# A change to a kernel

A Trainium2 kernel in raw Bass. Each change is traced through the code before it is run; then its result is given, and at the end why.

## The inputs

From the reference program:

~~~python
kernel_name = 'mk_conv_attn_hybrid_d4_conv_nchw128_5daa79'
~~~

The reference program's inputs, by name, type and shape:

~~~text
x: float32 [4, 128, 48, 48]
L0_conv_ln1_g: float32 [128]
L0_conv_ln1_b: float32 [128]
L0_conv_in_proj_w: float32 [512, 128]
L0_conv_conv_w: float32 [256, 1, 3, 3]
L0_conv_conv_b: float32 [256]
L0_conv_x_proj_w: float32 [4, 40, 256]
L0_conv_dt_w: float32 [4, 256, 8]
L0_conv_dt_b: float32 [4, 256]
L0_conv_A_logs: float32 [4, 256, 16]
L0_conv_Ds: float32 [4, 256]
L0_conv_outn_g: float32 [256]
L0_conv_outn_b: float32 [256]
L0_conv_out_proj_w: float32 [128, 256]
L1_conv_w_off: float32 [27, 128, 3, 3]
L1_conv_b_off: float32 [27]
L1_conv_weight: float32 [128, 128, 3, 3]
L1_conv_gamma: float32 [128]
L1_conv_beta: float32 [128]
L1_conv_run_mean: float32 [128]
L1_conv_run_var: float32 [128]
L2_attn_tok_W: float32 [128, 128]
L2_attn_tok_b: float32 [128]
L2_attn_ln1_g: float32 [8, 128]
L2_attn_ln1_b: float32 [8, 128]
L2_attn_Wq: float32 [8, 128, 128]
L2_attn_bq: float32 [8, 128]
L2_attn_Wk: float32 [8, 128, 128]
L2_attn_bk: float32 [8, 128]
L2_attn_Wv: float32 [8, 128, 128]
L2_attn_bv: float32 [8, 128]
L2_attn_Wo: float32 [8, 128, 128]
L2_attn_bo: float32 [8, 128]
L2_attn_ln2_g: float32 [8, 128]
L2_attn_ln2_b: float32 [8, 128]
L2_attn_W1: float32 [8, 128, 512]
L2_attn_b1: float32 [8, 512]
L2_attn_W2: float32 [8, 512, 128]
L2_attn_b2: float32 [8, 128]
L2_attn_proj: float32 [8, 44, 16]
L2_attn_enc_lin_W: float32 [128, 10]
L2_attn_enc_lin_b: float32 [10]
L2_attn_dec_lin_W: float32 [10, 128]
L2_attn_dec_lin_b: float32 [128]
L2_ffn_gate_w: float32 [64, 128]
L2_ffn_gate_b: float32 [64]
L2_ffn_weight1: float32 [64, 129, 512]
L2_ffn_weight2: float32 [64, 513, 128]
L3_attn_qkv_w: float32 [384, 128]
L3_attn_qkv_b: float32 [384]
L3_attn_out_w: float32 [128, 128]
L3_attn_out_b: float32 [128]
L3_ffn_gate_w: float32 [64, 128]
L3_ffn_gate_b: float32 [64]
L3_ffn_weight1: float32 [64, 129, 512]
L3_ffn_weight2: float32 [64, 513, 128]
~~~

## The kernel

This version passes the check below. Parts that the changes do not touch are left out, as marked.

~~~python
import numpy as np
import concourse.bass as bass
from concourse import mybir
from contextlib import ExitStack
F32 = mybir.dt.float32
BF16 = mybir.dt.bfloat16
I32 = mybir.dt.int32
U32 = mybir.dt.uint32
ALU = mybir.AluOpType
ACT = mybir.ActivationFunctionType
AX = mybir.AxisListType
TABLE = "natural_log_exp_and_others"
B, C, HH, WW = 4, 128, 48, 48
L = HH * WW
T = B * L
CH = 384
class Phase:
# ... lines 18 to 22 left out
    def ps(self, name, shape, dt=F32):
        return self.ctx.enter_context(self.nc.psum_tensor(f"{self.name}_{name}", shape, dt))
# ... lines 25 to 28 left out
    def put(self, kind, *key):
        self.total[kind] = self.total.get(kind, 0) + 1
        self.rank[kind, key] = self.total[kind]
        self.order.append((kind, key))
# ... lines 33 to 39 left out
    def __init__(self, ph, cost, hop=.2):
        self.ph, self.cost, self.hop = ph, cost, hop
# ... lines 42 to 44 left out
        return (kind, key) in self.ready
    def put(self, kind, *key, us=None):
        self.ph.put(kind, *key)
        engine, usual = self.cost[kind]
        self.free[engine] = max(self.now[0], self.free[engine]) + (usual if us is None else us)
        self.now[0] = self.ready[kind, key] = self.free[engine] + self.hop
# ... lines 51 to 82 left out
def layer0(nc, A, X, K):
    ph = Phase(nc, "a")
    S, upto = ph.sem, ph.upto
    N, CS, BP = 16, 480, 256
    CHUNK = [(c * CS, min(CS, L - c * CS)) for c in range(5)]
    ident = K["ident"]
    sz_dram = nc.dram_tensor("a_sz", (B, 128, 2, L), F32, kind="Internal").ap()
# ... lines 90 to 110 left out
    XC = ph.sb("XC", [128, 2, 2, L])
    Y = ph.sb("Y", [128, 2, L])
# ... lines 113 to 130 left out
    pA = ph.ps("pA", [128, 3, 512])
    pC = ph.ps("pC", [128, 512])
    pY = ph.ps("pY", [128, 2, 512])
    pM = ph.ps("pM", [128, 2, 512])
# ... lines 135 to 141 left out
    def xs(b, c):
        return X[:, b * L + CHUNK[c][0]:b * L + CHUNK[c][0] + CHUNK[c][1]]
# ... lines 144 to 165 left out
    banks, freed, bank = [((), k) for k in range(8)], {}, {}
# ... lines 167 to 345 left out
    for g in range(G):
        u, n = divmod(g, N)
# ... lines 348 to 390 left out
    conv_no = {key: k for k, key in enumerate(conv_ends)}
# ... lines 392 to 399 left out
    def piece(c):
        return slice(piece_of(c) * BP, piece_of(c) * BP + BP)
    def wait_lent(eng, place):
        for name, value in lent[place]:
            eng.wait_ge(S(name), value)
    with nc.Block() as block:
        @block.sync
        def _(sy):
# ... lines 408 to 411 left out
            for b in range(1, B):
                sy.dma_start(X[:, b * L:(b + 1) * L], A["x"][b]).then_inc(S("rest"), 16)
            for kind, key in ph.order:
# ... lines 415 to 419 left out
                elif kind == "b_centre":
# ... lines 421 to 427 left out
                    sy.dma_start(szi, sz_dram[b, :, :, piece(k)]).then_inc(S("szi"), 16)
# ... lines 429 to 433 left out
                elif kind == "b_load":
                    p = key[0]
                    u, n = divmod(2 * p, N)
# ... lines 437 to 443 left out
        def _(pe):
# ... lines 445 to 455 left out
            for kind, key in ph.order:
# ... lines 457 to 491 left out
                elif kind == "b_centre":
                    k = key[0]
                    p = wait_bank(kind, key)
                    y = [Y[:, j, piece(k)] for j in range(2)]
# ... lines 496 to 546 left out
                elif kind == "c_spread":
                    g = key[0]
                    u, n = divmod(g, N)
# ... lines 550 to 557 left out
                elif kind == "add":
                    g = key[0]
                    u, n = divmod(g, N)
# ... lines 561 to 581 left out
        def _(v):
# ... lines 583 to 613 left out
            for kind, key in ph.order:
# ... lines 615 to 637 left out
                elif kind == "b_res":
                    k = key[0]
                    x = X[:, k // 9 * L:(k // 9 + 1) * L][:, piece(k)]
# ... lines 641 to 661 left out
        def _(s):
# ... lines 663 to 666 left out
            for kind, key in ph.order:
# ... lines 668 to 733 left out
                elif kind == "px_second":
# ... lines 735 to 740 left out
                    s.activation(stk[0:32, u % 2, 0:z], p[0:32, 0:z], ACT.Copy).then_inc(S("px_high"), 1)
# ... lines 742 to 744 left out
                    s.activation(fb[0:104, 0:z], p[0:104, 0:z], ACT.Copy).then_inc(S("dts"), 1)
                elif kind in ("px_mid", "px_low"):
# ... lines 747 to 749 left out
                    if kind == "px_mid":
                        s.wait_ge(S("px_less1"), u + 1)
                        s.activation(stk[32:64, u % 2, 0:z], p[32:64, 0:z], ACT.Copy).then_inc(S(kind), 1)
                    else:
                        s.wait_ge(S("px_less2"), u + 1)
                        s.activation(stk[64:96, u % 2, 0:z], p[64:96, 0:z], ACT.Copy).then_inc(S(kind), 1)
# ... lines 756 to 787 left out
                elif kind == "dbu":
                    g = key[0]
                    u, n = divmod(g, N)
# ... lines 791 to 793 left out
                    if u % 5:
                        s.wait_ge(S("carry"), g - N + 1)
                        s.activation(at, carry[:, :, n], ACT.Copy).then_inc(S("joined"), 1)
                    else:
                        s.activation(at, ident[:, 0:2], ACT.Copy, scale=0.0).then_inc(S("joined"), 1)
                elif kind == "exp":
                    g = key[0]
                    u, n = divmod(g, N)
# ... lines 802 to 805 left out
                    for h in ((0, 1), (1, 0))[g % 2]:
# ... lines 807 to 810 left out
                            s.wait_ge(S("scan"), g - 1)
                        else:
                            wait_lent(s, 2 + k)
                        if g % (5 * N) < 2 and not (d and h):
                            at = 511 if d else 0 if h else 511 - CS
                            s.activation(pA[:, k, at:at + 1], K["one"], ACT.Copy, scale=0.0).then_inc(S("parted"), 1)
                        at = (1 - d if h else 512 - d - z)
                        s.activation(pA[:, k, at:at + z], delta[:, u % 2, h, 0:z], ACT.Exp,
                                     scale=al[:, o + 2 * d, h, n:n + 1]).then_inc(S(kind), 1)
                elif kind == "carry":
                    g = key[0]
                    u, n = divmod(g, N)
                    s.wait_ge(S("scan"), g + 1)
                    if g >= N:
                        s.wait_ge(S("joined"), g + 1)
                    s.activation(carry[:, :, n], edge(H[:, g % NH, :], g, True), ACT.Copy).then_inc(S(kind), 1)
                elif kind == "y_out":
                    u = key[0]
                    b, o, d, ck = units[u]
                    at, z = CHUNK[ck]
                    s.wait_ge(S("add"), N * (u + 1))
                    if b and u % UB < 5:
                        s.wait_ge(S("b_centre"), 9 * (b - 1) + -(-(at + z) // BP))
                    for h in range(2):
                        s.activation(view(Y[:, h, :], o, ck), flat(pY[:, h, 0:z]), ACT.Copy).then_inc(S(kind), 1)
        @block.gpsimd
        def _(g):
            g.memset(xpad[:, :, :, :], 0.0).then_inc(S("padded"), 1)
            for kind, key in ph.order:
                if kind == "si_min":
                    out = silu_buf(*key)
                    g.wait_ge(S("si_exp"), upto("si_exp", *key))
                    g.tensor_scalar(out, out, 1.0, 1e18, ALU.add, ALU.min).then_inc(S(kind), 1)
                elif kind == "b_norm":
                    k = key[0]
                    g.wait_ge(S("b_norm"), k + 1)
                    g.wait_ge(S("szi"), 16 * (k + 1))
                    g.tensor_tensor(t1, t1, szi, ALU.mult).then_inc(S("b_gate"), 1)
                elif kind == "sp_ln":
                    u, h = key
                    z, k = CHUNK[units[u][3]][1], 2 * u + h
                    g.wait_ge(S("sp_round"), k + 1)
                    g.tensor_tensor(sp[:, 1, 0:z], sp[:, 0, 0:z], sp[:, 1, 0:z], ALU.subtract).then_inc(S("sp_rest"), 1)
                elif kind == "du":
                    u, h = key
                    b, o, d, ck = units[u]
                    z, k = CHUNK[ck][1], 2 * u + h
                    dl, rest = delta[:, u % 2, h, 0:z], du[:, u % 2, h, 0:z]
                    g.wait_ge(S("sp_ln"), k + 1)
                    g.wait_ge(S("sp_rest"), k + 1)
                    g.tensor_tensor(dl, dl, sp[:, 1, 0:z], ALU.add).then_inc(S("sp_added"), 1)
                    g.wait_ge(S("sp_added"), k + 1)
                    g.wait_ge(S("sp_max"), k + 1)
                    g.tensor_tensor(dl, dl, rest, ALU.add).then_inc(S("delta"), 1)
                    g.wait_ge(S("delta"), k + 1)
                    g.tensor_tensor(flat(rest), flat(dl), view(XC[:, b % 2, h, :], o, ck), ALU.mult).then_inc(S(kind), 1)
                elif kind == "dbu":
                    i = key[0]
                    u, n = divmod(i, N)
                    z, p = size(i), i // 2
                    if i >= ND:
                        g.wait_ge(S("scan"), i - ND + 1)
                    g.wait_ge(S(f"b_loaded{p % NB}"), 16 * (p // NB + 1))
                    if n == 0:
                        g.wait_ge(S("du"), 2 * u + 2)
                    g.tensor_tensor(inner(dBu[:, i % ND, :], i), du[:, u % 2, :, 0:z],
                                    Bs[:, p % NB, i % 2, 0:z].unsqueeze(1).broadcast_to([128, 2, z]),
                                    ALU.mult).then_inc(S(kind), 1)
    ph.close()
def layer1(nc, A, X, K):
    ph = Phase(nc, "b")
    S, upto = ph.sem, ph.upto
    NT, NG = L // 128, 5
    ident = K["ident"]
    tab = [nc.dram_tensor(f"b_tab{b}", (49 * 49, 512), F32, kind="Internal").ap() for b in range(B)]
    tv = [t.rearrange("(y x) (q c) -> y x q c", y=49, q=4) for t in tab]
    w_off = ph.sb("w_off", [128, 9, 32])
    w_c = ph.sb("w_c", [128, 9, 128])
    col = ph.sb("col", [128, 4])
    boff = ph.sb("boff", [128, 1])
    base = ph.sb("base", [128, 2, NT * 9])
    zero = ph.sb("zero", [49, 256])
    xpad = ph.sb("xpad", [128, 50, 50])
    TT = ph.sb("TT", [48, 48, 128])
    off = ph.sb("off", [128, 2, CH])
    gath = ph.sb("gath", [128, NG, 9, 512])
    smp = ph.sb("smp", [128, 2, 9, 128])
    wt = ph.sb("wt", [128, 10, NT * 9])
    ti = ph.sb("ti", [128, NT * 9], I32)
    idx = ph.sb("idx", [128, 2, NT * 9], U32)
    wq = ph.sb("wq", [128, 2, NT * 9, 4])
    bn = ph.sb("bn", [128, 3])
    pW = ph.ps("pW", [128, 512])
    pH = ph.ps("pH", [128, 2, 512])
    pS = ph.ps("pS", [128, 2, 512])
    half = pH[:, :, :].rearrange("p k c -> p (k c)")[:, 0:768].rearrange("p (t c) -> p t c", t=3)
    pO = ph.ps("pO", [128, 512])
    pF = ph.ps("pF", [128, 512])
    pQ = ph.ps("pQ", [128, 512])
    turned = ((pQ[:, 0:384].rearrange("p (t k n) -> p k t n", t=3, k=4), 0, 4),
              (pF[:, 0:192].rearrange("p (t k n) -> p k t n", t=3, k=2), 4, 2))
    def tiled(x, c, k):
        return x[:, c * 27:(c + k) * 27].rearrange("p (k t n) -> p k t n", k=k, t=3)
    def pieces(b):
        return ([("rows", b, r4) for r4 in range(12)] + [("pad", b)] + [("offset", b, r, t) for r in range(2) for t in (2, 5, 8)] +
                [("weights", b, part) for part in range(4)])
    first = pieces(0)
    for piece in [first[12]] + first[0:6] + first[13:16] + first[6:12] + first[16:]:
        ph.put(*piece)
    ph.put("weigh", 0, 0)
# ... lines 921 to 931 stand in the diff
    ring = [(kind, key) for kind, key in ph.order if kind in ("rows", "turn")]
    place = {piece: u % 2 for u, piece in enumerate(ring)}
    def wait_ring(eng, kind, key):
        u = ring.index((kind, key))
# ... lines 936 to 941 stand in the diff
        @block.sync
        def _(sy):
            sy.wait_ge(S("zero"), 1)
            for b in range(B):
                sy.dma_start(tv[b][0, :, 0:2, :].rearrange("x q c -> x (q c)"), zero[:, :]).then_inc(S("edge"), 16)
                sy.dma_start(tv[b][48, :, 2:4, :].rearrange("x q c -> x (q c)"), zero[:, :]).then_inc(S("edge"), 16)
                for dst in (tv[b][1:49, 0, 0, :], tv[b][0:48, 0, 2, :], tv[b][1:49, 48, 1, :], tv[b][0:48, 48, 3, :]):
                    sy.dma_start(dst, zero[0:48, 0:128]).then_inc(S("edge"), 16)
            for b in range(B):
                for part in range(2):
                    y = slice(24 * part, 24 * part + 24)
                    sy.wait_ge(S("rows_out"), 12 * b + 6 * part + 6)
                    for dy in range(2):
                        for dx in range(2):
                            sy.dma_start(tv[b][1 - dy + y.start:1 - dy + y.stop, 1 - dx:49 - dx, 2 * dy + dx, :]
                                         .rearrange("y x c -> x y c"), TT[:, y, :]).then_inc(S("table"), 16)
        @block.gpsimd
        def _(g):
            g.wait_ge(S("edge"), 16 * 6 * B)
            for b in range(B):
                g.wait_ge(S("index"), b + 1)
                g.wait_ge(S("table"), 128 * (b + 1))
                for j in range(NT):
                    n = b * NT + j
                    for t in range(9):
                        if n >= NG and t % 4 == 0:
                            g.wait_ge(S("turned"), 3 * (n - NG) + t // 4 + 1)
                        g.indirect_dma_start(
                            out=gath[:, n % NG, t, :], out_offset=None, in_=tab[b],
                            in_offset=bass.IndirectOffsetOnAxis(ap=idx[:, b % 2, j * 9 + t:j * 9 + t + 1], axis=0)
                        ).then_inc(S(f"gather{n % NG}_{t // 3}"), 16)
        @block.tensor
        def _(pe):
            pe.wait_ge(S("load"), 80)
            for kind, key in ph.order:
                if kind == "rows":
                    b, r4 = key
                    wait_ring(pe, kind, key)
                    for r in range(4):
                        c0 = b * L + (r4 * 4 + r) * 48
                        m = pe.transpose(pS[0:48, place[kind, key], r * 128:(r + 1) * 128], X[:, c0:c0 + 48], ident)
                    m.then_inc(S("rows"), 1)
                elif kind == "offset":
                    b, r, t_end = key
                    u = 2 * b + r
                    if r == 0 and t_end == 2:
                        pe.wait_ge(S("padded"), b + 1)
                        if b:
                            pe.wait_ge(S("places"), b)
                            pe.wait_ge(S("mask_exp"), 2 * b)
                    if u and t_end == 2:
                        pe.wait_ge(S("offset_out"), u)
                    for t in range(t_end - 2, t_end + 1):
                        dy, dx = t // 3, t % 3
                        for k in range(4 if r == 0 else 2):
                            y = 8 * (4 * r + k) + dy
                            m = pe.matmul(pF[32 * k:32 * k + 32, 0:CH].rearrange("p (a b) -> p a b", b=48), w_off[:, t, :],
                                          xpad[:, y:y + 8, dx:dx + 48], start=t == 0, stop=t == 8, skip_group_check=True)
                    if t_end == 8:
                        m.then_inc(S("offset"), 1)
                elif kind == "weights" and key[1] == 0:
                    b = key[0]
                    pe.wait_ge(S("offset_out"), 2 * b + 2)
                    if b:
                        pe.wait_ge(S("mask_exp"), 2 * b)
                    for t in range(3):
                        ts = slice(t * 128, t * 128 + 128)
                        pe.transpose(pQ[:, ts], off[:, 0, ts], ident)
                        m = pe.transpose(pF[:, t * 64:t * 64 + 64], off[0:64, 1, ts], ident[0:64, 0:64])
                    m.then_inc(S("offset_turned"), 1)
                elif kind == "turn":
                    b, j, t_end = key
                    n = b * NT + j
# ... lines 1015 to 1017 left out
                    for t in range(4 * (t_end // 4), t_end + 1):
                        for q in range(2):
                            m = pe.matmul(pS[:, place[kind, key], (t % 4) * 128:(t % 4 + 1) * 128],
                                          gath[:, n % NG, t, q * 128:(q + 1) * 128], ident, start=q == 0, stop=q == 1,
                                          skip_group_check=True)
                    m.then_inc(S("turned"), 1)
                elif kind == "conv":
                    b, j = key
                    n = b * NT + j
                    pe.wait_ge(S("turn_out"), 3 * n + 3)
                    if n:
                        pe.wait_ge(S("conv_out"), n)
                    for t in range(9):
                        m = pe.matmul(pO[:, 0:128], w_c[:, t, :], smp[:, n % 2, t, :], start=t == 0, stop=t == 8,
                                      skip_group_check=True)
                    m.then_inc(S("conv"), 1)
        @block.vector
        def _(v):
            steps = 0
            def chained(ins):
                nonlocal steps
                steps += 1
                ins.then_inc(S("chain"), 1)
                v.wait_ge(S("chain"), steps)
            v.memset(zero[:, :], 0.0).then_inc(S("zero"), 1)
            v.memset(xpad[:, :, :], 0.0).then_inc(S("pad_zero"), 1)
            v.wait_ge(S("load"), 80)
            v.wait_ge(S("bn_root"), 1)
            chained(v.reciprocal(bn[:, 0:1], bn[:, 0:1]))
            chained(v.tensor_tensor(bn[:, 0:1], bn[:, 0:1], col[:, 0:1], ALU.mult))
            chained(v.tensor_tensor(bn[:, 1:2], bn[:, 0:1], col[:, 2:3], ALU.mult))
            v.tensor_tensor(bn[:, 2:3], col[:, 1:2], bn[:, 1:2], ALU.subtract).then_inc(S("bn"), 1)
            for kind, key in ph.order:
                if kind == "weights":
                    b, part = key
                    bb = b % 2
                    w = [wt[:, n, :] for n in range(10)]
                    if part == 0:
                        v.wait_ge(S("offset_turned"), b + 1)
                        for a in range(2):
                            for p, c, k in turned:
                                chained(v.tensor_tensor(tiled(w[a], c, k), tiled(base[:, a, :], c, k),
                                                        p[:, :, :, 9 * a:9 * a + 9], ALU.add))
                        v.sem_inc(S("places"), 1)
                    if part == 3:
                        v.wait_ge(S("mask_exp"), 2 * b + 2)
                        chained(v.tensor_scalar(w[9], w[9], 1.0, None, ALU.add))
                        chained(v.reciprocal(w[9], w[9]))
                    for a in {1: (0,), 2: (1,)}.get(part, ()):
                        p, f, c_, hi, lo = w[a], w[2 + a], w[4], w[5 + a], w[7 + a]
                        chained(v.tensor_scalar(p, p, -3.0, 51.0, ALU.max, ALU.min))
                        chained(v.tensor_copy(ti[:, :], p))
                        chained(v.tensor_copy(f, ti[:, :]))
                        chained(v.tensor_tensor(c_, f, p, ALU.is_gt))
                        chained(v.tensor_tensor(f, f, c_, ALU.subtract))
                        chained(v.tensor_tensor(p, p, f, ALU.subtract))
                        chained(v.tensor_scalar(hi, f, -1.0, None, ALU.is_ge))
                        chained(v.scalar_tensor_tensor(out=hi, in0=f, scalar=47.0, in1=hi, op0=ALU.is_le, op1=ALU.mult))
                        chained(v.tensor_scalar(f, f, -1.0, 47.0, ALU.max, ALU.min))
                        chained(v.tensor_tensor(lo, hi, p, ALU.mult))
                        chained(v.tensor_tensor(hi, hi, lo, ALU.subtract))
                    if part < 3:
                        continue
                    chained(v.tensor_tensor(w[6], w[6], w[9], ALU.mult))
                    chained(v.tensor_tensor(w[8], w[8], w[9], ALU.mult))
                    for q in range(4):
                        chained(v.tensor_tensor(wq[:, bb, :, q], w[5 + 2 * (q // 2)], w[6 + 2 * (q % 2)], ALU.mult))
                    chained(v.tensor_scalar(w[4], w[2], 49.0, 50.0, ALU.mult, ALU.add))
                    if b >= 2:
                        for k in range(3):
                            wait_gathered(v, (b - 1) * NT - 1, k)
                    v.tensor_tensor(idx[:, bb, :], w[4], w[3], ALU.add).then_inc(S("index"), 1)
                elif kind == "sample":
                    b, j = key
# ... lines 1092 to 1098 stand in the diff
                                               w.unsqueeze(3).broadcast_to([128, 3, 2, 128]), ALU.mult)
                    v.wait_ge(S("weights_out"), n + 1)
                    for k in range(3):
                        wait_gathered(v, n, k)
                        weigh(k, 1, g[:, 3 * k:3 * k + 3, 256:512]).then_inc(S("far"), 1)
                        if n or k:
                            v.wait_ge(S("halved"), 3 * n + k)
                        weigh(k, 0, half).then_inc(S("near"), 1)
                        v.wait_ge(S("far"), 3 * n + k + 1)
                        v.wait_ge(S("near"), 3 * n + k + 1)
                        v.tensor_tensor(g[:, 3 * k:3 * k + 3, 0:256], half, g[:, 3 * k:3 * k + 3, 256:512],
                                        ALU.add).then_inc(S("halved"), 1)
        @block.scalar
        def _(s):
            for dst, src in ((w_off[:, :, :], A["b_off"]), (w_c[:, :, :], A["b_w"]), (col[:, :], A["b_col"]),
                             (boff[:, :], A["b_boff"]), (base[:, :, :], A["b_base"])):
                s.dma_start(dst, src).then_inc(S("load"), 16)
            s.wait_ge(S("load"), 80)
            s.activation(bn[:, 0:1], col[:, 3:4], ACT.Sqrt, bias=K["eps5"]).then_inc(S("bn_root"), 1)
            s.preload_act_table_set(TABLE)
            for kind, key in ph.order:
                if kind == "rows":
                    b, r4 = key
                    u = 12 * b + r4
                    s.wait_ge(S("rows"), u + 1)
                    if b and r4 == 0:
                        s.wait_ge(S("table"), 128 * b)
                    s.activation(TT[:, r4 * 4:r4 * 4 + 4, :], pS[0:48, place[kind, key], :].rearrange("p (r c) -> p r c", r=4),
                                 ACT.Copy).then_inc(S("rows_out"), 1)
                elif kind == "pad":
                    b = key[0]
                    if b:
                        s.wait_ge(S("offset"), 2 * b)
                    else:
                        s.wait_ge(S("pad_zero"), 1)
                    s.activation(xpad[:, 1:49, 1:49], X[:, b * L:(b + 1) * L].rearrange("p (a b) -> p a b", b=48),
                                 ACT.Copy).then_inc(S("padded"), 1)
                elif kind == "offset" and key[2] == 8:
                    b, r, _ = key
                    z = 128 if r == 0 else 64
                    s.wait_ge(S("offset"), 2 * b + r + 1)
                    if b and r == 0:
                        s.wait_ge(S("offset_turned"), b)
                    s.activation(off[0:z, r, :], pF[0:z, 0:CH], ACT.Identity, bias=boff[0:z, :]).then_inc(S("offset_out"), 1)
                elif kind == "weights" and key[1] == 0:
                    b = key[0]
                    s.wait_ge(S("places"), b + 1)
                    for p, c, k in turned:
                        s.activation(tiled(wt[:, 9, :], c, k), p[:, :, :, 18:27], ACT.Exp, scale=-1.0).then_inc(S("mask_exp"), 1)
                elif kind == "weigh":
# ... lines 1149 to 1157 stand in the diff
                    n, u = b * NT + j, upto("turn", *key) - 1
                    t0, nt = 4 * (t_end // 4), t_end % 4 + 1
                    s.wait_ge(S("turned"), u + 1)
                    if n >= 2 and t_end == 3:
                        s.wait_ge(S("conv"), n - 1)
                    s.activation(smp[:, n % 2, t0:t0 + nt, :], pS[:, place[kind, key], 0:nt * 128].rearrange("p (t c) -> p t c", c=128),
                                 ACT.Copy).then_inc(S("turn_out"), 1)
                elif kind == "conv":
                    b, j = key
                    n = b * NT + j
                    c0 = b * L + j * 128
                    s.wait_ge(S("conv"), n + 1)
                    if n == 0:
                        s.wait_ge(S("bn"), 1)
                    s.activation(X[:, c0:c0 + 128], pO[:, 0:128], ACT.Relu, scale=bn[:, 0:1],
                                 bias=bn[:, 2:3]).then_inc(S("conv_out"), 1)
            s.wait_ge(S("conv_out"), B * NT)
    ph.close()
def layer2a(nc, A, X, K):
    ph = Phase(nc, "c")
    S, upto = ph.sem, ph.upto
    EPS, STEPS, WC = 1e-4, 8 * B, 1624
    ident = K["ident"]
    scr = nc.dram_tensor("c_scr", (B, 128, L), F32, kind="Internal").ap()
    sincos = ph.sb("sincos", [128, 2, L])
    kon = ph.sb("kon", [128, 2, 88])
    d2 = ph.sb("d2", [128, 8])
    hm = ph.sb("hm", [128, 3, 128])
    eps = ph.sb("eps", [128, 2, 88])
    ones = ph.sb("ones", [128, 32])
    nones = ph.sb("nones", [24, 128])
    misc = ph.sb("misc", [128, 128 + 10 + 10 + 2 + 1])
    tokw = ph.sb("tokw", [128, 128 + 10 + 2])
    decw = ph.sb("decw", [10, 128])
    W = ph.sb("W", [128, 2, WC + 13])
    be = ph.sb("be", [128, 2, 9])
    KF = ph.sb("KF", [128, 6, 4, 6, 44])
    V = ph.sb("V", [128, 2, 18, 128])
    Q = ph.sb("Q", [128, 2, L])
    U = ph.sb("U", [128, 4, CH])
    G = ph.sb("G", [128, 2, 4, CH])
    KS = ph.sb("KS", [128, 4, 264])
    VS = ph.sb("VS", [128, 3, 128])
    MX = ph.sb("MX", [128, 6, 24])
    dg = ph.sb("dg", [128, 2, 24])
    mx2 = ph.sb("mx2", [128, 24])
    mxs = ph.sb("mxs", [24, 25])
    npk = ph.sb("npk", [128, 8])
    cT = ph.sb("cT", [128, 2, 88])
    bs = ph.sb("bs", [128, 2, 2])
    CT = ph.sb("CT", [128, 2, 256])
    sr = ph.sb("sr", [128, 2, CH])
    un = ph.sb("un", [128, 2, CH])
    t1 = ph.sb("t1", [128, 2, CH])
    t2 = ph.sb("t2", [128, 2, CH])
    t3 = ph.sb("t3", [128, 2, CH])
    Mz = ph.sb("Mz", [128, 2, 3, 128])
    Mt = ph.sb("Mt", [128, 2, CH])
    qsq = ph.sb("qsq", [128, 2, CH])
    QFT = ph.sb("QFT", [128, 2, 4, CH])
    inv = ph.sb("inv", [128, 2, CH])
    P = ph.ps("P", [128, 8, 512])
    MATES = [row ^ 1 for row in range(32)]
    mask, sel = kon[:, 0, :], kon[:, 1, :]
    turn, turn0, mean0 = hm[:, 0, :], hm[:, 1, :], hm[:, 2, :]
    pos = G[:, :, :, :].rearrange("p a j c -> p (a j c)")
    spare = KF[:, :, :, :, :].rearrange("p c i g m -> p (c i g m)")
    def xs(n, c):
        return X[:, n % B * L + c * CH:n % B * L + (c + 1) * CH]
# ... lines 1227 to 1237 left out
    COST = {"cen": ("PE", .65), "sq": ("ACT", .51), "var": ("PE", .65), "rs": ("ACT", 1.15), "un": ("DVE", .57),
# ... lines 1239 to 1243 left out
            "k_sum": ("POOL", 1.03), "q_sum": ("POOL", 1.0), "k2": ("ACT", .52), "q2": ("POOL", .87),
# ... lines 1245 to 1256 left out
    rank, banks, kept, freed, bank, jobs = [0], [(0.0, j, ()) for j in range(8)], [False, False], {}, {}, []
    def emitted(kind, *key):
        return (kind, key) in ready
    def put(kind, *key):
        ph.put(kind, *key)
        engine, us = COST[kind]
        free[engine] = max(now[0], free[engine]) + us
        now[0] = ready[kind, key] = free[engine] + HOP
# ... lines 1265 to 1305 left out
        _, bank[kind, key], freed[kind, key] = first
# ... lines 1307 to 1310 left out
    def take_four(kind, *key, exp=False):
# ... lines 1312 to 1314 left out
        half = max((h for h in range(2) if not kept[h]), key=lambda h: sum(x[1] // 4 == h for x in banks))
        kept[half] = True
        while True:
            mine = [x for x in banks if x[1] // 4 == half]
# ... lines 1319 to 1327 left out
        bank[kind, key], freed[kind, key] = 4 * half, sum((x[2] for x in mine), ())
        put(kind, *key)
    def give_four(taker, kind, *key):
        half = bank[taker] // 4
        kept[half] = False
        for j in range(4):
            banks.append((ready[kind, key], 4 * half + j, ((kind, upto(kind, *key)),)))
    last, before = {}, {}
# ... lines 1336 to 1345 left out
    def ln(what, n, c):
        slot = ln_slot(what, n, c)
        before[what, n, c] = last.get(slot)
# ... lines 1349 to 1360 left out
        if what == "b" and 6 * n + c >= 4:
            for j in range(4):
                yield from until("up", *divmod(6 * n + c - 4, 6), j)
# ... lines 1364 to 1457 left out
    def weigh(n):
# ... lines 1459 to 1505 left out
    def queries(n, c):
        yield from until("q_sum", n, c)
        put("q2", n, c)
# ... lines 1509 to 1616 left out
        for key in args:
# ... lines 1618 to 1636 left out
    run((0, chain(token, (0, 4), *mine(0, 1, B))), (0, chain(token, (0, 5), *mine(1, 1, B))),
        (0, then(*(job for n in range(STEPS) for job in (weigh(n), context(n))))),
# ... lines 1639 to 1643 left out
    def half(kind, *key):
        return P[:, bank[kind, key]:bank[kind, key] + 4, :]
    def heads(kind, *key):
        return half(kind, *key)[:, :, 0:264].rearrange("p i (g m) -> p i g m", m=44)
    def diag(kind, *key):
        return half(kind, *key)[:, 0, 264:288]
# ... lines 1650 to 1659 left out
        return max(upto(kind, n, c) for c in range(6))
# ... lines 1661 to 1669 left out
    with nc.Block() as block:
        @block.sync
        def _(sy):
            sy.dma_start(W[:, 0, :], A["c_W"][0]).then_inc(S("weights0"), 16)
            sy.dma_start(pos[:, 0:L], A["c_pe"]).then_inc(S("pos"), 16)
            for b in range(B):
                sy.dma_start(scr[b], X[:, b * L:(b + 1) * L]).then_inc(S(f"saved{b}"), 16)
# ... lines 1677 to 1683 left out
            for b in range(2):
                sy.dma_start(spare[:, b * L:(b + 1) * L], scr[b]).then_inc(S("back0"), 16)
# ... lines 1686 to 1689 left out
        def _(pe):
# ... lines 1691 to 1701 left out
            for kind, key in ph.order:
                if kind == "p_mm":
# ... lines 1704 to 1711 left out
                    mm(p[:, 14:16], turn, w[:, WC + 11:WC + 13]).then_inc(S(kind), 1)
                elif kind == "p_turn":
# ... lines 1714 to 1717 left out
                    if j == 0:
                        mm(p[:, 0:384], turn0, w[:, 0:384])
                        m = mm(p[:, 384:512], w[:, 384:512], turn)
                    elif j == 1:
                        m = mm(p[:, 0:512], turn0, w[:, 512:1024])
                    else:
                        for k in range(4):
                            m = mm(p[:, k * 128:(k + 1) * 128], w[:, 1024 + k * 128:1152 + k * 128], turn)
# ... lines 1726 to 1732 left out
                elif kind == "tw":
                    p = wait_bank(kind, key)
                    mm(p[:, 0:128], misc[:, 0:128], turn)
                    mm(p[:, 128:138], turn, misc[:, 128:138])
                    mm(p[:, 138:140], turn, misc[:, 148:150])
                    mm(p[0:10, 140:268], misc[:, 138:148], turn).then_inc(S(kind), 1)
# ... lines 1739 to 1769 left out
                elif kind == "kf":
# ... lines 1771 to 1774 left out
                    p = half(kind, n, c)
# ... lines 1776 to 1793 left out
                elif kind == "ctx":
# ... lines 1795 to 1800 left out
                    if c < 6:
                        for t in range(3):
                            j = 3 * c + t
                            for i, r in enumerate(rows):
                                m = mm(p[r, 0:88], V[:, n % 2, j, r],
                                       KF[:, c, i, 2 * t:2 * t + 2, :].rearrange("p h m -> p (h m)"), j == 0, False)
                    else:
# ... lines 1808 to 1812 left out
                        for t in range(3):
                            for i, r in enumerate(rows):
# ... lines 1815 to 1825 left out
                elif kind == "qd":
# ... lines 1827 to 1830 left out
                    p = half(kind, n, c)
# ... lines 1832 to 1836 left out
                    pe.wait_ge(S("q2"), upto("q2", n, c))
# ... lines 1838 to 1847 left out
                elif kind == "qft":
# ... lines 1849 to 1852 left out
                    p = half(kind, n, c)
                    rows = [slice(32 * i, 32 * i + 32) for i in range(4)]
                    for i, r in enumerate(rows):
                        mm(p[0:88, i, 0:CH], wsl(n, 1536, 88)[r, :], Q[r, n % 2, cs(c)], True, False)
                    pe.wait_ge(S("mt_out"), upto("mt_out", n, c))
                    for i, r in enumerate(rows):
# ... lines 1859 to 1876 left out
                elif kind == "up":
# ... lines 1878 to 1884 left out
                    mm(half("up", n, c // 2 * 2, 0)[:, j, 0:CH], wsl(n, 512 + j * 128, 128), U[:, (6 * n + c) % 4, :]).then_inc(S(kind), 1)
# ... lines 1886 to 1902 left out
                elif kind == "fin_mm":
# ... lines 1904 to 1906 left out
                    mm(p[:, 0:CH], turn, xs(b, c)).then_inc(S(kind), 1)
        @block.vector
        def _(v):
# ... lines 1910 to 1916 left out
            for kind, key in ph.order:
# ... lines 1918 to 1932 left out
                elif kind == "un":
# ... lines 1934 to 1936 left out
                    prev = before[key]
                    if what == "b":
                        if 6 * n + c >= 4:
                            v.wait_ge(S("up"), ups(*divmod(6 * n + c - 4, 6)))
# ... lines 1941 to 2066 left out
                elif kind == "fin":
# ... lines 2068 to 2070 left out
                    kept = spare[:, b * L:(b + 1) * L] if b < 2 else Q[:, b - 2, :]
# ... lines 2072 to 2074 left out
        def _(s):
# ... lines 2076 to 2082 left out
            for kind, key in ph.order:
                if kind == "sq":
# ... lines 2085 to 2091 left out
                    if before[key]:
                        s.wait_ge(S("un"), upto("un", *before[key]))
                    s.activation(ln_buffers(*key)[0], at("cen", key)[:, 0:CH] if what == "t" else xs(n, c),
                                 ACT.Square).then_inc(S(kind), 1)
                elif kind == "p_out":
# ... lines 2097 to 2099 left out
                    s.activation(W[:, i % 2, a0:a0 + z], at("p_turn", key)[:, 0:z], ACT.Copy).then_inc(S(kind), 1)
# ... lines 2101 to 2106 left out
                elif kind == "v_out":
# ... lines 2108 to 2112 left out
                    s.activation(V[:, n % 2, 3 * c:3 * c + 3, :], at("v", key)[:, 0:CH].rearrange("p (t n) -> p t n", t=3),
                                 ACT.Copy).then_inc(S(kind), 1)
# ... lines 2115 to 2118 left out
                elif kind == "kf_out":
# ... lines 2120 to 2127 left out
                    s.activation(d24, diag("kf", n, c).rearrange("p (t i h) -> p i t h", t=3, i=4), ACT.Copy).then_inc(S("kf_diag"), 1)
                    s.activation(KF[:, c, :, :, :], heads("kf", n, c), ACT.Copy).then_inc(S(kind), 1)
# ... lines 2130 to 2137 left out
                elif kind == "ctx_out":
# ... lines 2139 to 2142 left out
                    s.activation(CT[0:88, n % 2, :], at("ctx_turn", key)[0:88, 0:256], ACT.Copy).then_inc(S(kind), 1)
                elif kind == "mt_out":
# ... lines 2145 to 2149 left out
                    s.activation(Mt[:, c % 2, :], at("mt", key)[:, 0:CH], ACT.Copy).then_inc(S(kind), 1)
                elif kind == "q_exp":
# ... lines 2152 to 2156 left out
                    s.activation(QFT[0:88, c % 2, :, :], half("qft", n, c)[0:88, :, 0:CH], ACT.Exp).then_inc(S(kind), 1)
# ... lines 2158 to 2168 left out
                elif kind == "gelu":
# ... lines 2170 to 2177 left out
                    s.activation(G[:, c % 2, j, :], half("up", n, c // 2 * 2, 0)[:, j, 0:CH], ACT.Gelu, bias=bias(n, 3 + j)
# ... lines 2179 to 2196 left out
        def _(g):
            for kind, key in ph.order:
# ... lines 2199 to 2237 left out
                elif kind == "q2":
# ... lines 2239 to 2248 left out
def experts(nc, A, X, K, name):
    ph = Phase(nc, name)
    S = ph.sem
    E, GE, NB = 64, 4, 4
    NG = E // GE
# ... lines 2254 to 2260 left out
    LG = ph.sb("LG", [128, 2, L])
    R = ph.sb("R", [128, L])
    P = ph.sb("P", [128, 2, L])
# ... lines 2264 to 2271 left out
    orow = R[:, 0:NG * 128].rearrange("p (n o) -> p n o", o=128)
# ... lines 2273 to 2277 left out
    bank = [ph.ps(f"bank{n}", [128, 512]) for n in range(8)]
# ... lines 2279 to 2292 left out
    for q in range(5):
        ph.put("turn", 0, q)
# ... lines 2295 to 2297 left out
    for q in range(5):
        ph.put("turn", 1, q)
# ... lines 2300 to 2302 left out
    for n in range(NG):
        ph.put("flip", n)
        if n + 1 < NG:
# ... lines 2306 to 2311 left out
    ph.put("down", NG - 1)
    for m in range(12, NG):
# ... lines 2314 to 2318 left out
    def xs(b, c):
        return X[:, b * L + c * CH:b * L + (c + 1) * CH]
    with nc.Block() as block:
        @block.sync
        def _(sy):
            for n in range(NG):
# ... lines 2325 to 2332 left out
        def _(pe):
            def mm(out, lhsT, rhs, start=True, stop=True):
                return pe.matmul(out, lhsT, rhs, start=start, stop=stop, skip_group_check=True)
            for kind, key in ph.order:
# ... lines 2337 to 2363 left out
                elif kind == "turn":
# ... lines 2365 to 2415 left out
                elif kind == "collect":
# ... lines 2417 to 2419 left out
                    for pr in range(2):
                        m = mm(bank[4 + pr][:, 0:128], rows[:, pr, 60 - 4 * n:188 - 4 * n], orow[:, n, :], n == 0,
                               n == NG - 1)
# ... lines 2423 to 2434 left out
        def _(v):
            v.memset(H[:, :, :, :, :], 0.0).then_inc(S("h_zero"), 1)
            for kind, key in ph.order:
# ... lines 2438 to 2506 left out
                elif kind == "mix":
                    v.wait_ge(S("collected"), NG)
# ... lines 2509 to 2516 left out
        def _(s):
# ... lines 2518 to 2523 left out
            for kind, key in ph.order:
# ... lines 2525 to 2553 left out
                elif kind == "turn":
# ... lines 2555 to 2558 left out
                    s.activation(PT[:, pr, 4 * q:4 * q + z, :],
                                 bank[k % 4][:, 0:z * 128].rearrange("p (t n) -> p t n", n=128),
                                 ACT.Copy).then_inc(S("turn_out"), 1)
# ... lines 2562 to 2570 left out
def attention(nc, A, X, K):
    ph = Phase(nc, "e")
    S, upto = ph.sem, ph.upto
    SCALE = float(1.0 / np.sqrt(32))
    NT, QB, NP, NR, SLACK = L // 128, 512, 12, 4, 2
# ... lines 2576 to 2581 left out
    Q = ph.sb("Q", [128, 2, L])
    Kt = ph.sb("K", [128, 2, L])
    V = ph.sb("V", [128, 2, NT, 128])
# ... lines 2585 to 2591 left out
    slot = [ph.ps(f"slot{n}", [128, 2, QB]) for n in range(3)]
    pO = ph.ps("pO", [128, QB])
    pZ = ph.ps("pZ", [128, QB])
    blocks = [(b, j) for b in range(B) for j in range(5)]
    def width(j):
        return min(QB, L - j * QB)
# ... lines 2598 to 2609 left out
    now, put, aside, until, spawn = line.now, line.put, line.aside, line.until, line.spawn
    pairs, freed, place, wanted = [(0.0, k, ()) for k in range(3)], {}, {}, [0]
    def take(kind, *key, us=None):
# ... lines 2613 to 2622 left out
        _, place[kind, key], freed[kind, key] = first
        put(kind, *key, us=us)
    def give(taker, *pieces):
        pairs.append((max(line.ready[piece] for piece in pieces), place[taker],
# ... lines 2627 to 2629 left out
    def scores(n, t):
# ... lines 2631 to 2651 left out
        for hp in range(2):
            _, place["score", (n, t, hp)], freed["score", (n, t, hp)] = pairs.pop(0)
# ... lines 2654 to 2664 left out
    def main():
        for n, (b, j) in enumerate(blocks):
            for t in range(tiles(j)[-1] + 1):
                yield from scores(n, t)
    def outputs():
        for n, (b, j) in enumerate(blocks):
# ... lines 2671 to 2721 left out
    def extra(kind, *key):
        if kind == "ln":
            b, g = key
            if gno(b, g) >= 2:
                yield from until("v", *divmod(gno(b, g) - 2, 5))
            yield from take("ln", *key)
            spawn(normed(*key))
        elif kind == "qk":
            yield from until("xn", *key)
            if key[0] >= 2:
                stuck[0] = True
                yield from until("score", 5 * (key[0] - 1) - 1, NT - 1)
                yield from until("av", 5 * (key[0] - 1) - 1, NT - 1)
# ... lines 2735 to 2796 left out
    for n, (b, j) in enumerate(blocks[1:], 1):
# ... lines 2798 to 2801 left out
        for k, piece in enumerate(ahead):
            todo.insert((k + 1) * (len(todo) + k) // (len(ahead) + 1), piece)
        plan += todo + [("neg", n)]
    done, stuck = [0], [False]
    tile_at = [(n, t) for n, (b, j) in enumerate(blocks) for t in range(tiles(j)[-1] + 1)]
    tile_no = {key: k for k, key in enumerate(tile_at)}
# ... lines 2808 to 2820 left out
    def group(b, g):
        return slice(b * L + g * QB, b * L + g * QB + width(g))
# ... lines 2823 to 2826 left out
    with nc.Block() as block:
        @block.tensor
        def _(pe):
            def mm(out, lhsT, rhs, start=True, stop=True):
                return pe.matmul(out, lhsT, rhs, start=start, stop=stop, skip_group_check=True)
            def wait_slot(kind, key):
                for name, value in freed[kind, key]:
                    pe.wait_ge(S(name), value)
                return slot[place[kind, key]]
# ... lines 2836 to 2838 left out
            for kind, key in ph.order:
# ... lines 2840 to 2843 left out
                elif kind == "var":
# ... lines 2845 to 2847 left out
                    mm(slot[place["ln", key]][:, 1, 0:width(g)], K["j128"], sqr[:, k % 2, 0:width(g)]
# ... lines 2849 to 2936 left out
        def _(v):
# ... lines 2938 to 2945 left out
            for kind, key in ph.order:
                if kind == "xn":
# ... lines 2948 to 2950 left out
                    if k >= 2:
                        v.wait_ge(S("v"), upto("v", *divmod(k - 2, 5)))
                        v.wait_ge(S("k"), upto("qk", *divmod(k - 2, 5)))
                    v.tensor_tensor(xn[:, k % 2, 0:width(g)], slot[place["ln", key]][:, 0, 0:width(g)],
                                    sqr[:, k % 2, 0:width(g)], ALU.mult).then_inc(S(kind), 1)
                elif kind == "k_out":
                    b, g = key
                    v.wait_ge(S("k"), upto("qk", b, g))
                    if b >= 2 and g == 0:
                        v.wait_ge(S("score"), 2 * upto("score", 5 * (b - 1) - 1, NT - 1))
                    v.tensor_scalar(Kt[:, b % 2, g * QB:g * QB + width(g)], slot[place["qk", key]][:, 1, 0:width(g)],
                                    w[:, 513:514], None, ALU.add).then_inc(S(kind), 1)
                elif kind == "most_out":
# ... lines 2964 to 2967 left out
                    sl = slot[place["most", key]]
# ... lines 2969 to 2985 left out
                elif kind == "masked":
                    n, t, hp = key
                    sl = slot[place["score", key]]
# ... lines 2989 to 3001 left out
                elif kind == "residual":
# ... lines 3003 to 3006 left out
                    v.scalar_tensor_tensor(out=x, in0=slot[place["proj", key]][:, 0, 0:width(j)], scalar=bias[:, :], in1=x,
# ... lines 3008 to 3010 left out
        def _(s):
# ... lines 3012 to 3015 left out
            for kind, key in ph.order:
                if kind == "square":
# ... lines 3018 to 3020 left out
                    if k >= 2:
                        s.wait_ge(S("xn"), upto("xn", *divmod(k - 2, 5)))
                    s.activation(sqr[:, k % 2, 0:width(g)], slot[place["ln", key]][:, 0, 0:width(g)],
                                 ACT.Square).then_inc(S(kind), 1)
                elif kind == "rstd":
# ... lines 3026 to 3028 left out
                    s.activation(r, slot[place["ln", key]][:, 1, 0:width(g)], ACT.Ln,
# ... lines 3030 to 3032 left out
                elif kind == "q_out":
                    b, g = key
                    s.wait_ge(S("q"), upto("qk", b, g))
                    if b >= 2 and g == 0:
                        s.wait_ge(S("score"), 2 * upto("score", 5 * (b - 1) - 1, NT - 1))
                    s.activation(Q[:, b % 2, g * QB:g * QB + width(g)], slot[place["qk", key]][:, 0, 0:width(g)],
                                 ACT.Identity, bias=w[:, 512:513]).then_inc(S(kind), 1)
                elif kind == "v_out":
# ... lines 3041 to 3043 left out
                    if b >= 2 and g == 0:
                        s.wait_ge(S("av"), upto("av", 5 * (b - 1) - 1, NT - 1))
                    s.activation(V[:, b % 2, 4 * g:4 * g + z, :],
                                 slot[place["v", key]][:, 0, 0:z * 128].rearrange("p (t n) -> p t n", n=128),
                                 ACT.Copy).then_inc(S(kind), 1)
                elif kind == "neg_out":
# ... lines 3050 to 3054 left out
                    s.activation(neg[:, n % NR, 0:width(j)], slot[place["neg", key]][:, 0, 0:width(j)], ACT.Copy,
                                 scale=-1.0).then_inc(S(kind), 1)
                elif kind == "exp":
# ... lines 3058 to 3071 left out
                    s.activation(P[:, pbuf(n, t, hp), :, 0:z], slot[place["score", key]][:, :, 0:z], ACT.Exp,
# ... lines 3073 to 3098 left out
def program(nc, A, out, only="abcdef"):
    with ExitStack() as held:
# ... lines 3101 to 3106 left out
        with nc.Block() as block:
            @block.sync
            def _(sy):
                sy.dma_start(cst[:, 0, :], A["ident"]).then_inc(loaded, 16)
                sy.dma_start(X[:, 0:L], A["x"][0]).then_inc(loaded, 16)
# ... lines 3112 to 3124 left out
        with nc.Block() as block:
            @block.sync
            def _(sy):
                for b in range(B):
                    sy.dma_start(out[b], X[:, b * L:(b + 1) * L]).then_inc(stored, 16)
                sy.wait_ge(stored, 16 * B)
def layout(i):
# ... lines 3132 to 3134 left out
    a["x"] = asc(i["x"].reshape(B, C, L))
# ... lines 3136 to 3158 left out
    pos = np.arange(L).reshape(18, 128).T[:, :, None]
# ... lines 3160 to 3162 left out
    pos = np.arange(L, dtype=f)
# ... lines 3164 to 3211 left out
def kernel(**inputs):
# ... lines 3213 to 3220 left out
    out = nc.dram_tensor("out_0", (B, C, L), F32, kind="ExternalOutput").ap()
# ... lines 3222 to 3224 left out
~~~

## The check

Each version is built for the chip and then run in the instruction-level simulator with its race detector on. The run must end, and the outputs must be finite and agree with the reference within bounds. A version can fail by a data race, a semaphore race, a deadlock, NaN or inf, wrong values, a read of memory that it has not written, or a refusal by the build. The simulator fills memory that was never written with NaN and refuses most reads of bytes that still belong to an earlier tile.

## Change 1, to the kernel above

~~~diff
--- before.py
+++ after.py
@@ -921,11 +921,11 @@
     for b in range(B):
         ahead = pieces(b + 1) if b + 1 < B else []
         for j in range(NT):
+            if b * NT + j + 1 < B * NT:
+                ph.put("weigh", *divmod(b * NT + j + 1, NT))
             ph.put("sample", b, j)
             for piece in ahead[j:12:12] + ahead[12 + j:13 + j]:
                 ph.put(*piece)
-            if b * NT + j + 1 < B * NT:
-                ph.put("weigh", *divmod(b * NT + j + 1, NT))
             for t in (3, 7, 8):
                 ph.put("turn", b, j, t)
             ph.put("conv", b, j)
@@ -936,6 +936,8 @@
         if u >= 2:
             before, its = ring[u - 2]
             eng.wait_ge(S(before + "_out"), upto(before, *its))
+    def corner(n):
+        return pW[:, n % 2 * 64:n % 2 * 64 + 36]
     def wait_gathered(eng, n, k):
         eng.wait_ge(S(f"gather{n % NG}_{k}"), 16 * 3 * (n // NG + 1))
     with nc.Block() as block:
@@ -1092,7 +1094,7 @@
                     n = b * NT + j
                     g = gath[:, n % NG, :, :]
                     def weigh(k, q2, out):
-                        w = pW[:, 0:36].rearrange("p (t q) -> p t q", q=4)[:, 3 * k:3 * k + 3, 2 * q2:2 * q2 + 2]
+                        w = corner(n).rearrange("p (t q) -> p t q", q=4)[:, 3 * k:3 * k + 3, 2 * q2:2 * q2 + 2]
                         return v.tensor_tensor(out.rearrange("p t (q c) -> p t q c", q=2),
                                                g[:, 3 * k:3 * k + 3, 256 * q2:256 * q2 + 256]
                                                .rearrange("p t (q c) -> p t q c", q=2),
@@ -1149,9 +1151,9 @@
                     b, j = key
                     n = b * NT + j
                     s.wait_ge(S("index"), b + 1)
-                    if n:
-                        s.wait_ge(S("near"), 3 * n)
-                    s.activation(pW[:, 0:36], wq[:, b % 2, j * 9:(j + 1) * 9, :].rearrange("p t q -> p (t q)"),
+                    if n >= 2:
+                        s.wait_ge(S("near"), 3 * (n - 1))
+                    s.activation(corner(n), wq[:, b % 2, j * 9:(j + 1) * 9, :].rearrange("p t q -> p (t q)"),
                                  ACT.Copy).then_inc(S("weights_out"), 1)
                 elif kind == "turn":
                     b, j, t_end = key
~~~

### Trace

1. The hunks in order.
 - Hunk 1: `ph.put("weigh", ...n+1)` moves from after `sample n` and the `ahead` pieces to before `sample n`. This touches the order of pieces on the queues.
 - Hunk 2: new `corner(n)`, columns 0..35 (even n) or 64..99 (odd n) of `pW`.
 - Hunk 3: VectorE's `weigh` in `sample` reads `corner(n)` in place of `pW[:, 0:36]`.
 - Hunk 4: ScalarE writes `corner(n)`, and its wait loosens from `near >= 3n` to, for n >= 2, `near >= 3(n-1)`.

2. Hunk 1, deadlock question: can ScalarE's `weigh n+1` wait on something later in its own queue?
 - It needs `index >= b+1` and `near >= 3n`, that is, all of sample n-1.
 - First trip: `weigh(0,0)` and then `weigh(0,1)` need only `index >= 1`, from `weights (0,3)`, which was put earlier.
 - Middle, n=5: `weigh 6` needs near 15, from samples 0..4, all earlier in VectorE's order.
 - Batch edge, b=0 j=17: `weigh(1,0)` needs `index >= 2`. `ahead` has 12+1+6+4 = 23 pieces, and index 22 is put at j=10, so it precedes.
 - Last: at n=71 the guard `72 < 72` is false and no extra piece is put.
 - No cycle appears here.

3. Do the `rows`/`turn` ring places shift? `ring` keeps only kinds `rows` and `turn`, and `weigh` is neither. Their relative order is unchanged, so `place` is too.

4. `corner` shapes and bounds. 36 columns rearranged with q=4 give t=9; slices 3k..3k+2 and 2*q2..2*q2+1 stay inside. The highest column is 99 < 512. Operands are fp32; a ScalarE write and a VectorE read of PSUM are legal.
 - For `weigh(0, 0, half)`, the output is in PSUM, the tensor input `g` in SBUF and the weights in PSUM: one PSUM input, legal.

5. Are the bytes written before they are read? Sample n first does `v.wait_ge(S("weights_out"), n + 1)`, and ScalarE issues weigh 0, 1, 2, ... in order with one increment each. At n=0 count 1 covers columns 0..35; at n=1 count 2 covers 64..99. This closes for uninitialised data.

6. Are the bytes of one half overwritten while still read? `weigh 2` writes columns 0..35 and waits `near >= 3`, met by sample 0's third near. Sample 0's last far read of the corner is issued before that near; the Trainium skill states that the VectorE queue is strict FIFO. The same 64-column half is therefore not reused early: at n=71 the wait is near 210, samples 0..69.

7. `wq` lifetime: `weigh n+1` reads `wq[:, b % 2]` earlier than before. Batch 2's `wq` half 0 is written during batch 1 at j=10, after VectorE passed sample (0,17) with `weights_out >= 18`. All batch 0 reads are done. Closed.

8. Bank question: do the two corners lie in separate banks? `pW = ph.ps("pW", [128, 512])` in F32 is 512*4 = 2048 bytes per partition, exactly one bank. Byte offsets 0..143 and 256..399 are both in it, on all 128 partitions, so on all four quadrants. The Trainium skill's PSUM page states that any two different engines on one bank × quadrant at once raise a collision, disjoint columns included, and that the guard must go by bank.

9. What orders ScalarE's write of `corner(n+1)` against VectorE's reads of `corner(n)`?
 - At n=5: ScalarE's `weigh 6` is released by near 15, the end of sample 4. VectorE's sample 5 is released by `weights_out >= 6`, given by `weigh 5`, plus its gathers.
 - Sample 5's six reads of columns 64..99 give near 16..18; `weigh 6` waits for none of them, and sample 5 does not wait for `weights_out` 7.
 - Other paths: before `weigh 6`, ScalarE runs turn and conv of n=4, which need `turned` and so sample 4's products only. None reaches sample 5, and none holds VectorE back.
 - Before the change `weigh 6` waited for near 18, after all of those reads; that ordering has gone.

10. Does it overlap in practice? While ScalarE finishes `turn 4` and `conv 4`, VectorE can already be in sample 5, doing six `[128, 3, 256]` multiplies with `corner(5)`. ScalarE then writes `corner(6)` at once. At n=0, `weigh 1` directly follows `weigh 0`, while sample 0 also waits for gathers, so the first pair may miss in time though nothing orders it.

11. Weighing. The order change, shapes, indices, `wq` and half reuse hold. The single fault is the unordered ScalarE write and VectorE reads in `pW`'s one bank, present for every n from 0 to 70. No deadlock or uninitialised read precedes it. The forecast is that the check reports a PSUM bank conflict on `pW`.

Verdict before the run: it fails with a data race (chance of passing: 6 in 100).

### Result

The version failed with a data race.

~~~text
PsumBankConflict: PSUM bank conflict (core 0): DVE READ(b_pW) and the earlier Activation WRITE(b_pW) both use PSUM bank 0, partitions 0-31, and nothing orders them: the earlier instruction is Activation instruction #7082 and engine DVE is only synchronized with Activation instructions through #7081.
Prior Instruction I-53984 : ACT Activation wait:S[b_index]>=1 out=[dt.float32@b_pW_set+64:[[512, 128], [1, 36]]] in=[dt.float32@b_wq_set+36:[[1296, 128], [1, 36]], 0, 1, 0] func=ActivationFunctionType.Copy  update:S[b_weights_out]++1
Current Instruction I-52129 : DVE TensorTensor wait:S[b_gather0_0]>=48 out=[dt.float32@b_gath_set+256:[[23040, 128], [512, 3], [1, 256]]] in=[dt.float32@b_gath_set+256:[[23040, 128], [512, 3], [1, 256]], dt.float32@b_pW_set+2:[[512, 128], [4, 3], [1, 2], [0, 128]]] op=AluOpType.mult  update:S[b_far]++1
~~~

## Trying a fix

Steps 8 and 9 found it: Activation #7082, I-53984, writes `b_pW` from column 64, DVE I-52129 reads from column 2, synchronized only through #7081. Early copying needs storage outside that bank; the eight printed PSUM banks are taken, so SBUF must hold both corners.

~~~diff
--- before.py
+++ after.py
@@ -901,5 +901,5 @@
     wq = ph.sb("wq", [128, 2, NT * 9, 4])
     bn = ph.sb("bn", [128, 3])
-    pW = ph.ps("pW", [128, 512])
+    pW = ph.sb("pW", [128, 128])
     pH = ph.ps("pH", [128, 2, 512])
     pS = ph.ps("pS", [128, 2, 512])
~~~

In SBUF the two corners occupy disjoint bytes and have no bank rule; reuse of one corner still waits for `near` two samples later. The multiply gets two SBUF inputs, both starting at partition 0. The new tile takes 512 bytes per partition on top of about 197,600 printed, `X` included; the unprinted constants likely leave room below 208 KiB. The remaining risk is that total or a hidden second fault. Chance of passing: 90 in 100.

The patched version passed the check.

The run confirms that with the corners in SBUF the check finds no race and the tile fits; the patched version was not run on a chip. The patch cures the fault and keeps the early `weigh` and the looser wait. It gives up the weights' place in PSUM: the multiplies now have two SBUF inputs. "SBUF must hold both corners" is too strong, since moving one out of `pW` would also separate them. The total's `X` share and the constants rest on left-out lines.

## Why change 1 failed

The deciding rule is the one that step 8 cites and the message reports: two engines need ordering per PSUM bank and quadrant, not per address. Before the change, `s.wait_ge(S("near"), 3 * n)` held each write until the previous sample's reads were done.

A chip would be harmed where the accesses overlap: the Trainium skill measures `PSUM_COLLISION` with wrong reads, while a write that collided only with a read, as here, landed intact.

The trace in hindsight. Steps 8 and 9 decided it. The message names the n=0 pair. Step 10 had said this pair "may miss in time though nothing orders it"; the checker needs only the missing order. Whether these two overlap in time on a chip stays open. The recounts hold: 23 ahead pieces, index 22 at j=10, near 15 for `weigh` 6, near 210 for n=71. Step 9's account of what `turned` waits for leans on left-out lines (1015 to 1017); the n=0 pair does not need it. The patched version leaves steps 2, 5, 6 and 7 as they were, since it changes only where the corners lie.

To carry over. When a PSUM buffer is double-buffered between two engines and a wait is loosened, check that the two copies lie in different banks (or quadrants); disjoint columns of one bank and quadrant still need an ordering between the two engines' accesses.
